# Value-slot indexing in the attention product, wait thresholds, and the per-period ordering of work on TensorE, ScalarE and VectorE in the fused cross-attention and FFN kernel

A Trainium2 kernel in raw Bass, reviewed for correctness before it was run.

## The reference

~~~python
import numpy as np
import jax
import jax.numpy as jnp
def _softmax(x, axis=-1):
    return jax.nn.softmax(x, axis=axis)
def _gelu(x):
    return jax.nn.gelu(x, approximate=True)
def _silu(x):
    return jax.nn.silu(x)
def _sigmoid(x):
    return jax.nn.sigmoid(x)
def _layernorm(x, axis=-1, eps=1e-05):
    m = jnp.mean(x, axis=axis, keepdims=True)
    v = jnp.var(x, axis=axis, keepdims=True)
    return (x - m) / jnp.sqrt(v + eps)
def _scatter_add(tgt, idx, src, axis=0):
    return tgt.at[idx].add(src)
def _segment_sum(src, seg, n):
    return jax.ops.segment_sum(src, seg, n)
kernel_name = 'mk_xattn_ffn_d1_seqx_r8_e0f634'
def setup_inputs(seed: int=0):
    np.random.seed(seed)
    _w = jnp.asarray
    def _rec_inputs():
        import jax
        import jax.numpy as jnp
        _rk = jax.random.key(seed)
        x = -0.0002928 + 1 * jax.random.normal(jax.random.fold_in(_rk, 1), (128, 64, 128), jnp.float32)
        _lenS = 64 - jax.random.randint(jax.random.fold_in(_rk, 7), (128,), 0, max(1, 64 // 4) + 1, jnp.int32)
        _lenS2 = 64 - jax.random.randint(jax.random.fold_in(_rk, 8), (128,), 0, max(1, 64 // 4) + 1, jnp.int32)
        _ctx_1024P = jax.random.normal(jax.random.fold_in(_rk, 11), (128, 16, 128), jnp.float32)
        _ctx_1024c = jax.random.dirichlet(jax.random.fold_in(_rk, 511), 0.3 * jnp.ones((16,), jnp.float32), (128, 64))
        _ctx_1024t = jnp.einsum('bsk,bkd->bsd', _ctx_1024c, _ctx_1024P)
        _ctx_1024t = _ctx_1024t * jax.lax.rsqrt(jnp.mean(jnp.square(_ctx_1024t)) + 1e-12) * 0.953939
        ctx_1024 = -1.39393e-06 + 0.999914 * (_ctx_1024t + 0.3 * jax.random.normal(jax.random.fold_in(_rk, 611), (128, 64, 128), jnp.float32))
        _validS = jnp.arange(64)[None, :] < _lenS[:, None]
        _validS2 = jnp.arange(64)[None, :] < _lenS2[:, None]
        _causal = jnp.tril(jnp.ones((64, 64), dtype=bool))
        mask_BxS2_bf0 = jnp.logical_not(jnp.ones((128, 64), dtype=bool))
        return (x, ctx_1024, mask_BxS2_bf0)
    x, ctx_1024, mask_BxS2_bf0 = _rec_inputs()
    def _L0_xattn_setup():
        import jax, jax.numpy as jnp
        import numpy as np
        DIM = 128
        HEADS = 16
        DIM_HEAD = 64
        INNER = HEADS * DIM_HEAD
        B, N = (2, 256)
        SCALE = DIM_HEAD ** (-0.5)
        key = jax.random.key(seed)
        ks = jax.random.split(key, 9)
        s_in = 1.0 / np.sqrt(DIM)
        s_inner = 1.0 / np.sqrt(INNER)
        return {'q': jax.random.normal(ks[0], (B, N, DIM), jnp.float32), 'k': jax.random.normal(ks[1], (B, N, DIM), jnp.float32), 'v': jax.random.normal(ks[2], (B, N, DIM), jnp.float32), 'Wq': jax.random.normal(ks[3], (DIM, INNER), jnp.float32) * s_in, 'Wk': jax.random.normal(ks[4], (DIM, INNER), jnp.float32) * s_in, 'Wv': jax.random.normal(ks[5], (DIM, INNER), jnp.float32) * s_in, 'Wo': jax.random.normal(ks[6], (INNER, DIM), jnp.float32) * s_inner, 'bo': jax.random.normal(ks[7], (DIM,), jnp.float32) * s_inner, 'mask': jnp.zeros((B, N), dtype=bool)}
    _L0_xattn_all = _L0_xattn_setup()
    _L0_xattn_in = {k: v for k, v in _L0_xattn_all.items() if k in ('Wq', 'Wk', 'Wv', 'Wo', 'bo')}
    del _L0_xattn_all
    def _L0_ffn_setup():
        import jax, jax.numpy as jnp
        import numpy as np
        HIDDEN = 128
        INNER = 512
        def _weight_quant(w):
            scale = 1.0 / jnp.clip(jnp.mean(jnp.abs(w)), 1e-05)
            wq = jnp.clip(jnp.round(w * scale), -1.0, 1.0) / scale
            return w + jax.lax.stop_gradient(wq - w)
        def _act_quant(x):
            scale = 127.0 / jnp.clip(jnp.max(jnp.abs(x), axis=-1, keepdims=True), 1e-05)
            xq = jnp.clip(jnp.round(x * scale), -128.0, 127.0) / scale
            return x + jax.lax.stop_gradient(xq - x)
        def _bitlinear(x, w):
            return jnp.einsum('bsi,oi->bso', _act_quant(x), _weight_quant(w))
        key = jax.random.key(seed)
        k0, k1, k2, k3 = jax.random.split(key, 4)
        x = jax.random.normal(k0, (4, 256, HIDDEN), dtype=jnp.float32)
        w_gate = jax.random.normal(k1, (INNER, HIDDEN), dtype=jnp.float32) / np.sqrt(HIDDEN)
        w_up = jax.random.normal(k2, (INNER, HIDDEN), dtype=jnp.float32) / np.sqrt(HIDDEN)
        w_down = jax.random.normal(k3, (HIDDEN, INNER), dtype=jnp.float32) / np.sqrt(INNER)
        return {'x': x, 'w_gate': w_gate, 'w_up': w_up, 'w_down': w_down}
    _L0_ffn_all = _L0_ffn_setup()
    _L0_ffn_in = {k: v for k, v in _L0_ffn_all.items() if k in ('w_gate', 'w_up', 'w_down')}
    del _L0_ffn_all
    return {'x': x, 'ctx_1024': ctx_1024, 'mask_BxS2_bf0': mask_BxS2_bf0, 'L0_xattn_Wq': _L0_xattn_in['Wq'], 'L0_xattn_Wk': _L0_xattn_in['Wk'], 'L0_xattn_Wv': _L0_xattn_in['Wv'], 'L0_xattn_Wo': _L0_xattn_in['Wo'], 'L0_xattn_bo': _L0_xattn_in['bo'], 'L0_ffn_w_gate': _L0_ffn_in['w_gate'], 'L0_ffn_w_up': _L0_ffn_in['w_up'], 'L0_ffn_w_down': _L0_ffn_in['w_down']}
def reference(x, ctx_1024, mask_BxS2_bf0, L0_xattn_Wq, L0_xattn_Wk, L0_xattn_Wv, L0_xattn_Wo, L0_xattn_bo, L0_ffn_w_gate, L0_ffn_w_up, L0_ffn_w_down):
    import jax
    import jax.numpy as jnp
    def _L0_xattn_ref(q, k, v, Wq, Wk, Wv, Wo, bo, mask):
        import jax, jax.numpy as jnp
        import numpy as np
        DIM = 128
        HEADS = 16
        DIM_HEAD = 64
        INNER = HEADS * DIM_HEAD
        B, N = (2, 256)
        SCALE = DIM_HEAD ** (-0.5)
        b, n, _ = q.shape
        h, d = (HEADS, DIM_HEAD)
        def split_heads(x):
            return x.reshape(b, n, h, d).transpose(0, 2, 1, 3)
        qh = split_heads(q @ Wq)
        kh = split_heads(k @ Wk)
        vh = split_heads(v @ Wv)
        dots = jnp.einsum('bhid,bhjd->bhij', qh, kh) * SCALE
        mask_value = -jnp.finfo(dots.dtype).max
        dots = jnp.where(mask[:, None, None, :], mask_value, dots)
        causal = jnp.triu(jnp.ones((n, n), dtype=bool), k=1)
        dots = jnp.where(causal[None, None, :, :], mask_value, dots)
        attn = jax.nn.softmax(dots, axis=-1)
        out = jnp.einsum('bhij,bhjd->bhid', attn, vh)
        out = out.transpose(0, 2, 1, 3).reshape(b, n, h * d)
        return out @ Wo + bo
    def _L0_ffn_ref(x, w_gate, w_up, w_down):
        import jax, jax.numpy as jnp
        import numpy as np
        HIDDEN = 128
        INNER = 512
        def _weight_quant(w):
            scale = 1.0 / jnp.clip(jnp.mean(jnp.abs(w)), 1e-05)
            wq = jnp.clip(jnp.round(w * scale), -1.0, 1.0) / scale
            return w + jax.lax.stop_gradient(wq - w)
        def _act_quant(x):
            scale = 127.0 / jnp.clip(jnp.max(jnp.abs(x), axis=-1, keepdims=True), 1e-05)
            xq = jnp.clip(jnp.round(x * scale), -128.0, 127.0) / scale
            return x + jax.lax.stop_gradient(xq - x)
        def _bitlinear(x, w):
            return jnp.einsum('bsi,oi->bso', _act_quant(x), _weight_quant(w))
        gate = jax.nn.silu(_bitlinear(x, w_gate))
        up = _bitlinear(x, w_up)
        return _bitlinear(gate * up, w_down)
    x = x + _L0_xattn_ref(_layernorm(x, axis=-1), ctx_1024, ctx_1024, L0_xattn_Wq, L0_xattn_Wk, L0_xattn_Wv, L0_xattn_Wo, L0_xattn_bo, mask_BxS2_bf0)
    x = x + _L0_ffn_ref(_layernorm(x, axis=-1), L0_ffn_w_gate, L0_ffn_w_up, L0_ffn_w_down)
    return x
_drawn_inputs = setup_inputs
def setup_inputs(seed=0):
    import zlib
    import numpy as np
    out = dict(_drawn_inputs(seed))
    spreads = {}
    factors = {}
    for name, (base, spread) in spreads.items():
        noise = np.random.default_rng([zlib.crc32(name.encode()), seed]).standard_normal(out[name].shape)
        drawn = base * np.exp(spread * noise) if base else spread * noise
        out[name] = jnp.asarray(drawn.astype(out[name].dtype))
    for name, factor in factors.items():
        out[name] = (out[name] * factor).astype(out[name].dtype)
    return out
~~~

## The kernel before

This version gave wrong values:

~~~text
output 0 (128, 64, 128): relative error 1.755e-01 (under 2e-2 is asked for); farthest at (65, 62, 121): 0.22445565462112427 for -1.7150589227676392
~~~

Parts that the change does not touch are left out, as marked.

~~~python
import math
from contextlib import ExitStack
import numpy as np
import concourse.bass as bass
from concourse import mybir
F32 = mybir.dt.float32
F32R = mybir.dt.float32r
BF16 = mybir.dt.bfloat16
U8 = mybir.dt.uint8
ALU = mybir.AluOpType
ACT = mybir.ActivationFunctionType
AX = mybir.AxisListType.X
P = 128
FLT_MAX = float(np.finfo(np.float32).max)
ROUND = 1.5 * 2.0**23
EPS_LN = 1e-5
EPS_Q = 1e-5
QMAX = 127.0
def build(nc, x, ctx, mask, wq, wk, wv, wo, bo, w_gate, w_up, w_down, ident, causal, chooser, out):
    B, S, D = x.shape
    INNER = wq.shape[1]
    DH = 64
    H = INNER // DH
    HP = H // 2
    F = w_gate.shape[0]
    FB = F // P
    PAIRS = B * S // P
    TILES = PAIRS
    QB = 4
    R = P // QB
    QUADS = B // QB
    GP = 4
    GROUPS = PAIRS // GP
    BANK = 512
    SCALE = DH ** -0.5
# ... lines 36 to 40 left out
    with ExitStack() as es:
        sb = lambda name, shape, dt=F32: es.enter_context(nc.sbuf_tensor(name, shape, dt))
        sem = lambda name: es.enter_context(nc.semaphore(name))
        ps = lambda name, n: es.enter_context(nc.psum_tensor(name, [P, n * BANK], F32))
# ... lines 45 to 51 left out
        banks = [ps_up[:, 0:BANK], ps_up[:, BANK:], ps_low[:, :], ps_kv[:, :],
                 ps_a[:, :], ps_b[:, :], ps_g[:, :], ps_u[:, :]]
        id_sb = sb("id_sb", [P, P])
        causal_sb = sb("causal_sb", [P, S + R])
# ... lines 56 to 84 left out
        v_rows = [sb(f"v_rows{i}", [P, HP, D]) for i in range(4)]
        vp = [sb(f"vp{i}", [P, 2, HP, D]) for i in range(2)]
        vq = [sb(f"vq{i}", [P, 2, QB, D]) for i in range(2)]
        prob_up = sb("prob_up", [P, H, S])
        prob_low = sb("prob_low", [P, H, R])
        prob_t = sb("prob_t", [P, HP + QB, P])
        row_max = [sb(f"row_max{i}", [P, H]) for i in range(2)]
        row_sum = sb("row_sum", [P, 2, H])
# ... lines 93 to 109 left out
        wo_sb = cut(6).rearrange("p (a d) -> p a d", d=D)
        f_raw = vp[1][:, :, :, :].rearrange("p b a e -> p (b a e)")[:, 0:3 * F].rearrange("p (w f) -> p w f", w=3)
        tern = [hid[:, 0, :], hid[:, 1, :], gated[:, 1, :]]
        ones_sb = xn2[:, 0, :]
# ... lines 114 to 137 left out
        ctxt_ready, xnt_ready, k_ready, v_ready, scores_ready = (sem(n) for n in (
            "ctxt_ready", "xnt_ready", "k_ready", "v_ready", "scores_ready"))
        pt_ready, attn_ready, xqt_ready, gate_ready, up_ready, ht_moved, down_ready = (sem(n) for n in (
            "pt_ready", "attn_ready", "xqt_ready", "gate_ready", "up_ready", "ht_moved", "down_ready"))
        late_ready = sem("late_ready")
        ctxt_evac, xnt_evac, k_evac, v_evac, pt_evac, xqt_evac, exp_done, tanh_done = (sem(n) for n in (
            "ctxt_evac", "xnt_evac", "k_evac", "v_evac", "pt_evac", "xqt_evac", "exp_done", "tanh_done"))
        hq_ready = sem("hq_ready")
        ctlo_ready, biased, max_done, sum_step, ln1_step, xn_ready = (sem(n) for n in (
# ... lines 147 to 152 left out
        HEADS_BY_PARITY = [*range(0, H, 2), *range(1, H, 2)]
        SUM_STEPS, LN1_STEPS, LN2_STEPS, H_STEPS = 4, 5, 12, 10
        V_UNITS = K_UNITS = 8
        N_BANK = (6, 7, 5, 3)
        live = lambda n, back=0: 0 <= n - back < QUADS
        makes_k = lambda n: live(n) and n // 2 + 1 < GROUPS
        fills = lambda n: 0 if not live(n) else V_UNITS + (K_UNITS if makes_k(n) else 0)
        def ln1_pairs(n):
            return [m for m in ([2, 3] if n == 0 else [n + 3]) if live(n) and 2 * m < TILES]
        PERIODS = range(QUADS + 2)
        block = es.enter_context(nc.Block())
        @block.sync
        def _(sp):
            sp.dma_start(mask_u8.rearrange("b (n j) -> b n j", j=S),
                         mask.rearrange("(n b) j -> b n j", b=QB)).then_inc(mask_in, 16)
            sp.dma_start(causal_sb[:], causal).then_inc(small_in, 16)
            sp.dma_start(choose_f[:], chooser).then_inc(small_in, 16)
            sp.dma_start(id_sb[:], ident).then_inc(id_in, 16)
            for w, src in enumerate((wk, wq, wv)):
                sp.dma_start(w_raw[w], src).then_inc(wqkv_in[w], 16)
            def load_x(dst, g, done):
                for q in range(GP):
                    sp.dma_start(dst[:, q, :], tile_rows(x, GP * g + q)).then_inc(done, 16)
            load_x(x_in[0], 0, x_loaded[0])
            sp.dma_start(ctx_in[0][:], ctx_g[0]).then_inc(ctx_loaded[0], 16)
            for w, t in enumerate((w_gate, w_up)):
                sp.dma_start(f_raw[:, w, :].rearrange("p (a d) -> p a d", d=D),
                             t.rearrange("(a p) d -> p a d", p=P)).then_inc(ffn_in, 16)
            sp.dma_start(f_raw[:, 2, :], w_down).then_inc(ffn_in, 16)
            sp.dma_start(wo_sb, wo.rearrange("(a p) e -> p a e", p=P)).then_inc(wo_in, 16)
            sp.dma_start(bo_sb[:], bo.rearrange("(o d) -> o d", o=1).broadcast_to([P, D])).then_inc(bo_in, 16)
            load_x(x_res[0], 0, xres_loaded[0])
            load_x(x_in[1], 1, x_loaded[1])
            sp.dma_start(ctx_in[1][:], ctx_g[1]).then_inc(ctx_loaded[1], 16)
            def load_inputs(g):
                sp.wait_ge(xn_ready, GP * (g - 2) + GP)
                load_x(x_in[g % 2], g, x_loaded[g % 2])
                sp.wait_ge(ctxt_ready, g - 1)
                sp.dma_start(ctx_in[g % 2][:], ctx_g[g]).then_inc(ctx_loaded[g % 2], 16)
            def move_v(n, i):
                c, h2 = i // 2, i % 2
                sp.wait_ge(v_evac, V_UNITS * n + 2 * i + 2)
                for b in range(2):
                    sp.dma_start(vp[c][h2 * S:(h2 + 1) * S, b, :, :],
                                 v_rows[i][b * S:(b + 1) * S, :, :]).then_inc(vp_moved[i], 16)
                for a2 in range(2):
                    h4 = 2 * a2 + h2
                    for b in range(2):
                        sp.dma_start(vq[c][h4 * R:(h4 + 1) * R, b, :, :],
                                     v_rows[i][b * S:b * S + R, QB * a2:QB * a2 + QB, :]).then_inc(vq_moved[i], 16)
            def store(k):
                sp.wait_ge(x2_done, k + 1)
                g = k // GP
                sp.dma_start(tile_rows(out, k), x1[g % 2][:, k % GP, :]).then_inc(stored[g % 2], 16)
            load_inputs(2)
            for n in PERIODS:
                g, r = n // 2, n % 2
                if live(n, 2):
                    for c in range(2):
                        sp.wait_ge(hb_ready, 2 * (n - 2) + c + 1)
                        sp.wait_ge(down_ready, n - 2)
                        sp.dma_start_transpose(hid_t[:, c, :, :], hid_b[:, c, :]).then_inc(ht_moved, 16)
                if makes_k(n) and r == 1:
                    sp.wait_ge(x1_done, 2 * g)
                    load_x(x_res[(g + 1) % 2], g + 1, xres_loaded[(g + 1) % 2])
                if live(n):
                    sp.wait_ge(attn_ready, n)
                    for i in range(4):
                        move_v(n, i)
                if live(n) and r == 1 and g + 3 < GROUPS:
                    load_inputs(g + 3)
                if live(n, 2):
                    for c in range(2):
                        store(2 * (n - 2) + c)
            for i in range(2):
                sp.wait_ge(stored[i], 16 * GP * (GROUPS // 2))
        @block.tensor
        def _(pe):
            mm = nc.tensor.matmul
            pe.wait_ge(mask_step, 2)
            for k in range(4):
                mm(banks[k], choose[:], mask_bf[:, k * BANK:(k + 1) * BANK],
                   start=True, stop=True).then_inc(maskrow_ready, 1)
            def transpose_ctx(par, dst):
                for k in range(GP):
                    t = nc.tensor.transpose(dst[:, k * P:(k + 1) * P], ctx_in[par][:, k, :], id_sb[:])
                t.then_inc(ctxt_ready, 1)
            def transpose_x(par, dst):
                for k in range(GP):
                    t = nc.tensor.transpose(dst[:, k * P:(k + 1) * P], xn[par][:, k, :], id_sb[:])
                t.then_inc(xnt_ready, 1)
            def transpose_weights(w):
                pe.wait_ge(wqkv_in[w], 16)
                for half in range(2):
                    if w < 2:
                        pe.wait_ge(bias_done, 2 * (2 * w + half) + 2)
                    for k in range(4):
                        a = 4 * half + k
                        t = nc.tensor.transpose(banks[2 * w + half][:, k * P:(k + 1) * P],
                                                w_raw[w][:, a * P:(a + 1) * P], id_sb[:])
                    t.then_inc(wt_ready, 1)
# ... lines 254 to 260 left out
            for par in range(2):
                r = slice(DH * par, DH * par + DH)
                for half in range(2):
                    for k in range(4):
                        a = 4 * half + k
                        t = mm(banks[2 * par + half][:, k * P:(k + 1) * P], w_t[0][r, a, :], w_t[1][r, a, :],
                               start=True, stop=True)
                    t.then_inc(m_ready, 1)
            def k_unit(h, par, dst):
                hi, lo = m_hi[:, h % 2, h // 2, :], m_lo[:, h % 2, h // 2, :]
                mm(dst, hi, ct_hi[par][:], start=True, stop=False)
                mm(dst, hi, ct_lo[par][:], start=False, stop=False)
                mm(dst, lo, ct_hi[par][:], start=False, stop=True).then_inc(k_ready, 1)
            def v_unit(p, u, dst):
                h2, half = u // 2, u % 2
                hi, lo = (w[:, h2, 4 * half:4 * half + 4, :].rearrange("p a e -> p (a e)") for w in (n_hi, n_lo))
                par, cols = p // GP % 2, slice(p % GP * P, p % GP * P + P)
                mm(dst, ct_hi[par][:, cols], hi, start=True, stop=False)
                mm(dst, ct_hi[par][:, cols], lo, start=False, stop=False)
                mm(dst, ct_lo[par][:, cols], hi, start=False, stop=True).then_inc(v_ready, 1)
            pe.wait_ge(ctlo_ready, 1)
            for n, h in enumerate(HEADS_BY_PARITY):
# ... lines 283 to 286 left out
                if n == 4:
                    pe.wait_ge(wt_evac, 6)
                    pe.wait_ge(xn_ready, GP)
                    transpose_x(0, ps_a)
                if n == 8:
                    pe.wait_ge(absum_done, 3)
                    pe.wait_ge(const_set, 3)
                    mm(ps_low[:, 0:3], ones_sb, f_sum, start=True, stop=True).then_inc(mean_ready, 1)
                if n >= 4:
                    pe.wait_ge(k_evac, n - 3)
                k_unit(h, 0, banks[(6, 7, 0, 1)[n % 4]])
            def rest_of_setup():
# ... lines 299 to 303 left out
                pe.wait_ge(wo_in, 16)
                pe.wait_ge(k_evac, H)
                pe.wait_ge(m_lo_done, 4)
                for par in range(2):
                    r = slice(DH * par, DH * par + DH)
                    for half in range(2):
                        for k in range(4):
                            a = 2 * k + half
                            t = mm(banks[N_BANK[2 * par + half]][:, k * P:(k + 1) * P], w_t[2][r, a, :], wo_sb[r, a, :],
                                   start=True, stop=True)
                        t.then_inc(n_ready, 1)
                pe.wait_ge(xnt_evac, 1)
                for a in range(HP):
                    t = mm(ps_a[:, 0:D], w_t[2][:, a, :], wo_sb[:, a, :], start=(a == 0), stop=(a == HP - 1))
                t.then_inc(nsum_ready, 1)
                pe.wait_ge(n_lo_done, 1)
                transpose_ternary(0, ps_g)
                pe.wait_ge(n_lo_done, 2)
                transpose_ternary(1, ps_u)
                pe.wait_ge(nsum_done, 1)
                transpose_ternary(2, ps_a)
            def fill(n, i):
                if i >= fills(n):
                    return
                if i == 0:
                    pe.wait_ge(biased, 2 * n + 1)
                elif i == 2:
                    pe.wait_ge(biased, 2 * n + 2)
                elif i >= 4:
                    wait_copied(n, i - 4)
                elif i == 3 and n:
                    wait_copied(n - 1, fills(n - 1) - 1)
                if n == 0 and i < 4:
                    pe.wait_ge(n_lo_done, 4 if i == 3 else i + 1)
                if i < V_UNITS:
                    v_unit(2 * n + i // 4, i % 4, banks[i % 4])
                else:
                    if i == V_UNITS and n % 2 == 0:
                        pe.wait_ge(ctlo_ready, n // 2 + 2)
                    k_unit(8 * (n % 2) + i - V_UNITS, (n // 2 + 1) % 2, banks[i % 4])
            def wait_copied(n, i):
                if i < V_UNITS:
                    pe.wait_ge(v_evac, V_UNITS * n + i + 1)
                else:
                    pe.wait_ge(k_evac, H + K_UNITS * n + i - V_UNITS + 1)
            def scores(n):
                g, r0, par = n // 2, n % 2, n // 2 % 2
                if r0 == 0:
                    pe.wait_ge(k_evac, H * g + H)
                    pe.wait_ge(xnt_evac, g + 1)
                if n == 0:
                    pe.wait_ge(mean_done, 1)
                else:
                    wait_copied(n - 1, fills(n - 1) - 3)
                for half in range(2):
                    for r in range(QB):
                        rows = slice(2 * r0 * P + r * R, 2 * r0 * P + r * R + R)
                        key = (r0 * QB + r) * S
                        t = mm(ps_up[r * R:(r + 1) * R, half * BANK:(half + 1) * BANK], xn_t[par][:, rows],
                               kp[par][:, half * 8:half * 8 + 8, key:key + S], start=True, stop=True)
                t.then_inc(scores_ready, 1)
                if n:
                    wait_copied(n - 1, fills(n - 1) - 2)
                for r in range(QB):
                    rows = slice((2 * r0 + 1) * P + r * R, (2 * r0 + 1) * P + r * R + R)
                    key = (r0 * QB + r) * S
                    t = mm(ps_low[r * R:(r + 1) * R, :], xn_t[par][:, rows],
                           kp[par][:, :, key:key + R], start=True, stop=True)
                t.then_inc(scores_ready, 1)
            def attend(n):
                pe.wait_ge(pt_evac, 3 * n + 3)
                for i in range(4):
                    pe.wait_ge(vp_moved[i], 32 * n + 32)
                    pe.wait_ge(vq_moved[i], 64 * n + 64)
                if n:
                    pe.wait_ge(x1_done, n)
                    pe.wait_ge(xqt_evac, n)
                for a in range(HP):
                    for r in range(QB):
                        t = mm(ps_a[r * R:(r + 1) * R, 0:D], prob_t[:, a, r * R:(r + 1) * R], vp[r // 2][:, r % 2, a, :],
                               start=(a == 0), stop=(a == HP - 1))
                for a in range(QB):
                    for r in range(QB):
                        t = mm(ps_a[r * R:(r + 1) * R, D:2 * D], prob_t[:, HP + a, r * R:(r + 1) * R],
                               vq[r // 2][:, r % 2, a, :], start=(a == 0), stop=(a == QB - 1))
                t.then_inc(attn_ready, 1)
            def turn(n):
                g = n // 2
                if not makes_k(n):
                    return
                if n >= 2:
                    pe.wait_ge(h_step, H_STEPS * (n - 2) + 4)
                if n == 0:
                    pe.wait_ge(tern_evac, 2)
                if n == 1:
                    pe.wait_ge(latesum_done, 2)
                if n % 2 == 0:
                    pe.wait_ge(ctx_loaded[(g + 1) % 2], 16 * ((g + 1) // 2 + 1))
                    transpose_ctx((g + 1) % 2, ps_u)
                else:
                    pe.wait_ge(xn_ready, GP * (g + 2))
                    transpose_x((g + 1) % 2, ps_u)
            def down(n):
                pe.wait_ge(ht_moved, 32 * n + 32)
                for c in range(2):
                    for k in range(FB):
                        t = mm(ps_b[:, c * D:(c + 1) * D], hid_t[:, c, k, :], wd_t[:, k, :], start=(k == 0), stop=(k == FB - 1))
                t.then_inc(down_ready, 1)
            def late(n):
                if n == 0:
                    pe.wait_ge(n_lo_done, 3)
                    pe.wait_ge(nsum_done, 1)
                pe.wait_ge(laterep_done, n // 2 + 1)
                mm(ps_b[:, 2 * D:3 * D], late_rep[:, n % 2 * QB:n % 2 * QB + QB, :].rearrange("p b i -> p (b i)"), n_sum[:],
                   start=True, stop=True).then_inc(late_ready, 1)
            def transpose_xq(n):
                for c in range(2):
                    pe.wait_ge(xq_ready, 2 * n + c + 1)
                    t = nc.tensor.transpose(ps_a[:, (2 + c) * D:(3 + c) * D], xq[:, c, :], id_sb[:])
                t.then_inc(xqt_ready, 1)
            def gate_up(n, c):
                if c == 0:
                    pe.wait_ge(xqt_evac, n + 1)
# ... lines 427 to 430 left out
                else:
                    pe.wait_ge(h_step, H_STEPS * n + 1)
                mm(ps_g[:, :], xq_t[:, c, :], wg_t[:], start=True, stop=True).then_inc(gate_ready, 1)
                if c == 0:
                    if makes_k(n + 1):
                        if (n + 1) % 2 == 0:
                            pe.wait_ge(latesum_done, (n + 1) // 2 + 2)
                        else:
                            pe.wait_ge(xnt_evac, (n + 1) // 2 + 2)
                else:
                    pe.wait_ge(h_step, H_STEPS * n + 2)
                mm(ps_u[:, :], xq_t[:, c, :], wu_t[:], start=True, stop=True).then_inc(up_ready, 1)
            def prob_transposes(n, part):
                flat = (prob_low if part == 2 else prob_up)[:, :, :].rearrange("p h j -> p (h j)")
# ... lines 445 to 448 left out
                        pe.wait_ge(x2_done, 2 * (n - 2) + 2)
                else:
                    pe.wait_ge(pt_evac, 3 * n + part)
                for k in range(4):
                    a = 4 * (part % 2) + k
                    t = nc.tensor.transpose(ps_b[:, k * P:(k + 1) * P], flat[:, a * P:(a + 1) * P], id_sb[:])
                t.then_inc(pt_ready, 1)
            for n in PERIODS:
                if live(n):
                    scores(n)
                if n == 0:
                    rest_of_setup()
                if live(n, 1):
                    attend(n - 1)
                fill(n, 0)
                fill(n, 1)
                turn(n)
                fill(n, 2)
                fill(n, 3)
                if live(n, 2):
                    down(n - 2)
                if live(n):
                    late(n)
                fill(n, 4)
                fill(n, 5)
                if live(n, 1):
                    transpose_xq(n - 1)
                fill(n, 6)
                if live(n, 1):
                    gate_up(n - 1, 0)
                fill(n, 7)
                fill(n, 8)
                if live(n):
                    prob_transposes(n, 0)
                fill(n, 9)
                fill(n, 10)
                if live(n):
                    prob_transposes(n, 1)
                fill(n, 11)
                if live(n, 1):
                    gate_up(n - 1, 1)
                fill(n, 12)
                if live(n):
                    prob_transposes(n, 2)
                fill(n, 13)
                fill(n, 14)
                fill(n, 15)
        @block.scalar
        def _(act):
            copy = lambda dst, src, **kw: nc.scalar.activation(dst, src, ACT.Copy, **kw)
            flat = lambda t: t.rearrange("p a d -> p (a d)")
            def take_ctx(g, src):
                act.wait_ge(ctxt_ready, g + 1)
                copy(ct_hi[g % 2][:], src[:, :]).then_inc(ctxt_evac, 1)
            def take_weights(w):
                for half in range(2):
                    act.wait_ge(wt_ready, 2 * w + half + 1)
                    copy(flat(w_t[w][:, 4 * half:4 * half + 4, :]), banks[2 * w + half]).then_inc(wt_evac, 1)
            take_weights(0)
            take_weights(1)
            take_ctx(0, ps_g)
            take_weights(2)
            for k in range(4):
                act.wait_ge(m_ready, k + 1)
                copy(flat(m_hi[:, k // 2, 4 * (k % 2):4 * (k % 2) + 4, :]), banks[k], scale=SCALE).then_inc(m_hi_done, 1)
# ... lines 514 to 516 left out
            def take_k(par, h, n, bank):
                act.wait_ge(k_ready, n)
                copy(kp[par][:, h, :], banks[bank]).then_inc(k_evac, 1)
            for n, h in enumerate(HEADS_BY_PARITY):
                if n == 4:
                    take_x(0, ps_a)
                take_k(0, h, n + 1, (6, 7, 0, 1)[n % 4])
            def exponential(n, c):
# ... lines 525 to 527 left out
            def rest_of_setup():
# ... lines 529 to 534 left out
                act.wait_ge(nsum_ready, 1)
                copy(n_sum[:], ps_a[:, 0:D], scale=1.0 / (S * R)).then_inc(nsum_done, 1)
                take_ternary(0, wg_t[:, :], ps_g[:, :])
                take_ternary(1, wu_t[:, :], ps_u[:, :])
                take_ternary(2, flat(wd_t[:, :, :]), ps_a[:, :])
            def take(n, i):
                if i >= fills(n):
                    return
# ... lines 543 to 552 left out
            def take_turn(n):
                if makes_k(n):
                    if n % 2 == 0:
                        take_ctx(n // 2 + 1, ps_u)
                    else:
                        take_x(n // 2 + 1, ps_u)
            def round_hid(n, c):
                act.wait_ge(h_step, H_STEPS * n + 9)
                copy(hid[:, c, :], hid[:, c, :], scale=qs3[:, c:c + 1], bias=ROUND).then_inc(hq_ready, 1)
            def take_xq(n):
                act.wait_ge(xqt_ready, n + 1)
                copy(xq_t[:, :, :].rearrange("p c i -> p (c i)"), ps_a[:, 2 * D:4 * D], bias=-ROUND).then_inc(xqt_evac, 1)
            def tanh(n, c):
                act.wait_ge(gate_ready, 2 * n + c + 1)
                act.wait_ge(ln2_step, LN2_STEPS * n + 11)
                nc.scalar.activation(gated[:, c, :], ps_g[:, :], ACT.Tanh, scale=g_half[:, c:c + 1]).then_inc(tanh_done, 1)
            def take_probs(n, part):
                act.wait_ge(pt_ready, 3 * n + part + 1)
                copy(flat(prob_t[:, 4 * part:4 * part + 4, :]), ps_b[:, :]).then_inc(pt_evac, 1)
            for n in PERIODS:
                if n == 0:
                    rest_of_setup()
                if live(n, 2):
                    round_hid(n - 2, 0)
                    round_hid(n - 2, 1)
                take(n, 0)
                take(n, 1)
                if live(n):
                    exponential(n, 0)
                take_turn(n)
                take(n, 2)
                if live(n):
                    exponential(n, 1)
                take(n, 3)
                take(n, 4)
                take(n, 5)
                if live(n, 1):
                    take_xq(n - 1)
                take(n, 6)
                if live(n, 1):
                    tanh(n - 1, 0)
                take(n, 7)
                take(n, 8)
                if live(n):
                    take_probs(n, 0)
                take(n, 9)
                take(n, 10)
                if live(n):
                    take_probs(n, 1)
                take(n, 11)
                if live(n, 1):
                    tanh(n - 1, 1)
                take(n, 12)
                if live(n):
                    take_probs(n, 2)
                take(n, 13)
                take(n, 14)
                take(n, 15)
        @block.vector
        def _(dve):
            v = nc.vector
            v.memset(ones_sb, 1.0).then_inc(const_set, 1)
            v.memset(neg_half[:], -0.5).then_inc(const_set, 1)
            v.memset(neg_round[:], -ROUND).then_inc(const_set, 1)
            flat = lambda t: t.rearrange("p a d -> p (a d)")
            dve.wait_ge(mask_in, 16)
            v.tensor_copy(mask_bf, mask_u8).then_inc(mask_step, 1)
            dve.wait_ge(small_in, 32)
            v.tensor_copy(choose[:], choose_f[:]).then_inc(mask_step, 1)
            n_bank = BANK // S
            for k in range(4):
                dve.wait_ge(maskrow_ready, k + 1)
                masked = banks[k].rearrange("p (n j) -> p n j", j=S)
                quads = slice(k * n_bank, (k + 1) * n_bank)
                v.scalar_tensor_tensor(bias_up[:, quads, :], masked, -FLT_MAX,
                                       causal_sb[:, 0:S].rearrange("p (o j) -> p o j", o=1).broadcast_to([P, n_bank, S]),
# ... lines 629 to 643 left out
            def ln1_apply(m):
                g = m // 2
                dve.wait_ge(rstd1_done, m + 1)
                for c in range(2):
                    q = 2 * (m % 2) + c
                    v.tensor_scalar(xn[g % 2][:, q, :], x_in[g % 2][:, q, :], mv1[:, c, 0:1], rs1[:, c:c + 1],
                                    ALU.subtract, ALU.mult).then_inc(xn_ready, 1)
            def split_ctx(g, src):
                dve.wait_ge(ctxt_evac, g + 1)
                v.tensor_tensor(ct_lo[g % 2][:], src[:, :], ct_hi[g % 2][:].bitcast(F32), ALU.subtract).then_inc(ctlo_ready, 1)
# ... lines 654 to 658 left out
            def m_low(k):
                dve.wait_ge(m_hi_done, k + 1)
                half = slice(4 * (k % 2), 4 * (k % 2) + 4)
                low_part(m_lo[:, k // 2, half, :], banks[k], m_hi[:, k // 2, half, :], SCALE, m_lo_done)
            ln1_stats(0)
            ln1_apply(0)
            split_ctx(0, ps_g)
            ln1_stats(1)
            m_low(0)
# ... lines 668 to 692 left out
            def rest_of_setup():
                for k in range(4):
                    dve.wait_ge(n_hi_done, k + 1)
                    half = slice(4 * (k % 2), 4 * (k % 2) + 4)
                    low_part(n_lo[:, k // 2, half, :], banks[N_BANK[k]], n_hi[:, k // 2, half, :], 1.0, n_lo_done)
            def shift_scores(n):
                dve.wait_ge(scores_ready, 2 * n + 1)
# ... lines 700 to 715 left out
            def first_residual(n):
                g, cols = n // 2, slice(2 * (n % 2), 2 * (n % 2) + 2)
                x1_n = x1[g % 2][:, cols, :]
                if g >= 2:
                    dve.wait_ge(stored[g % 2], 16 * GP * (g // 2))
                dve.wait_ge(attn_ready, n + 1)
                dve.wait_ge(late_added, n + 1)
                v.tensor_tensor(x1_n, ps_a[:, 0:2 * D].rearrange("p (c d) -> p c d", d=D), x_res[g % 2][:, cols, :],
                                ALU.add).then_inc(x1_done, 1)
                dve.wait_ge(x1_done, n + 1)
# ... lines 726 to 731 left out
                v.tensor_scalar(ve2[:], mv2[:, :, 1], EPS_LN, None, ALU.add).then_inc(ln2_step, 1)
            def quantise_x(n):
                g, f = n // 2, LN2_STEPS * n
                x1_n = x1[g % 2][:, 2 * (n % 2):2 * (n % 2) + 2, :]
# ... lines 736 to 753 left out
                v.scalar_tensor_tensor(h_scale[:], g_half[:], ws[:, 1:2], clip2[:], ALU.mult, ALU.mult).then_inc(ln2_step, 1)
            def gate_hid(n, c):
                f = H_STEPS * n + 2 * c
                dve.wait_ge(tanh_done, 2 * n + c + 1)
# ... lines 758 to 760 left out
                if n:
                    dve.wait_ge(hb_ready, 2 * (n - 1) + c + 1)
                v.tensor_tensor(hid[:, c, :], gated[:, c, :], ps_u[:, :], ALU.mult).then_inc(h_step, 1)
            def scale_hid(n):
                f = H_STEPS * n
# ... lines 766 to 776 left out
                v.tensor_scalar(o_scale[:], clip3[:], ws[:, 2:3], 1.0 / QMAX, ALU.mult, ALU.mult).then_inc(h_step, 1)
            def second_residual(n):
                dve.wait_ge(down_ready, n + 1)
                dve.wait_ge(h_step, H_STEPS * n + 10)
                for c in range(2):
                    o = x1[n // 2 % 2][:, 2 * (n % 2) + c, :]
                    v.scalar_tensor_tensor(o, ps_b[:, c * D:(c + 1) * D], o_scale[:, c:c + 1], o,
                                           ALU.mult, ALU.add).then_inc(x2_done, 1)
            def add_late(n):
                g = n // 2
                o = x_res[g % 2][:, 2 * (n % 2) + 1, :]
                dve.wait_ge(late_ready, n + 1)
                dve.wait_ge(xres_ready, g + 1)
                v.scalar_tensor_tensor(o, ps_b[:, 2 * D:3 * D], unseen[:, n:n + 1], o, ALU.mult, ALU.add).then_inc(late_added, 1)
            for n in PERIODS:
                if live(n):
                    shift_scores(n)
                if n == 0:
                    rest_of_setup()
                if live(n, 1):
                    first_residual(n - 1)
                pairs = ln1_pairs(n)
                if pairs:
                    ln1_stats(pairs[0])
                if live(n):
                    sum_rows(n, 0)
                if live(n, 1):
                    quantise_x(n - 1)
                if live(n):
                    sum_rows(n, 1)
                    invert_sums(n)
                if makes_k(n) and n % 2 == 0:
                    split_ctx(n // 2 + 1, ps_u)
                if live(n, 1):
                    gate_hid(n - 1, 0)
                if live(n, 2):
                    second_residual(n - 2)
                if live(n):
                    add_late(n)
                if pairs:
                    ln1_apply(pairs[0])
                if live(n, 1):
                    gate_hid(n - 1, 1)
                    scale_hid(n - 1)
                for m in pairs[1:]:
                    ln1_stats(m)
                    ln1_apply(m)
        @block.gpsimd
        def _(pool):
            p = nc.gpsimd
            def rstd(dst, src, done):
                p.tensor_tensor(dst[:], src[:], neg_half[:], ALU.pow).then_inc(done, 1)
            def residual(g):
                pool.wait_ge(xres_loaded[g % 2], 16 * GP * (g // 2 + 1))
                p.tensor_tensor(x_res[g % 2][:], x_res[g % 2][:],
                                bo_sb[:].rearrange("p (o d) -> p o d", o=1).broadcast_to([P, GP, D]),
                                ALU.add).then_inc(xres_ready, 1)
            def spread_late(g):
                pool.wait_ge(latesum_done, g + 1)
                if g:
                    pool.wait_ge(late_ready, 2 * g)
                p.tensor_copy(late_rep[:], late_sum[g % 2][:].rearrange("p (b o) -> p b o", o=1)
                              .broadcast_to([P, 2 * QB, R])).then_inc(laterep_done, 1)
            def rstd1(m):
# ... lines 841 to 850 left out
            for n in PERIODS:
# ... lines 852 to 868 left out
                if live(n):
                    pool.wait_ge(sum_step, SUM_STEPS * n + 4)
                    for half in range(2):
                        heads = slice(8 * half, 8 * half + 8)
                        p.tensor_tensor(prob_up[:, heads, :], prob_up[:, heads, :],
                                        rows(row_rec[:, 0, heads], 8, S), ALU.mult).then_inc(normed, 1)
                    p.tensor_tensor(prob_low[:], prob_low[:], rows(row_rec[:, 1, :], H, R), ALU.mult).then_inc(normed, 1)
                for m in ln1_pairs(n)[1:]:
                    rstd1(m)
                if n % 2 == 1 and makes_k(n):
                    residual(g + 1)
                    spread_late(g + 1)
_INS = ["x", "ctx_1024", "mask_BxS2_bf0", "L0_xattn_Wq", "L0_xattn_Wk", "L0_xattn_Wv", "L0_xattn_Wo",
        "L0_xattn_bo", "L0_ffn_w_gate", "L0_ffn_w_up", "L0_ffn_w_down"]
def kernel(**inputs):
# ... lines 884 to 890 left out
    S = inputs["x"].shape[1]
    R = S // 2
# ... lines 893 to 896 left out
    for name, a in arrays.items():
        args.append(nc.dram_tensor(name, a.shape, mybir.dt.from_np(a.dtype), kind="ExternalInput").ap())
    out = nc.dram_tensor("out", inputs["x"].shape, F32, kind="ExternalOutput").ap()
# ... lines 900 to 903 left out
~~~

## The change

The change makes `attend` read each head pair's value rows from the slot where the folded weights N placed them, so that probabilities and values belong to the same heads. It lets the first half of the scores start once half of a group's K heads have been evacuated, and it drops waits for zero. It also moves the transposes of the quantised activations, the second gate/up product, the quantisation and the context split earlier in each period, to shorten the chain from attention through the FFN.

~~~diff
--- before.py
+++ after.py
@@ -209,15 +209,17 @@
                 g, r = n // 2, n % 2
                 if live(n, 2):
                     for c in range(2):
                         sp.wait_ge(hb_ready, 2 * (n - 2) + c + 1)
-                        sp.wait_ge(down_ready, n - 2)
+                        if live(n, 3):
+                            sp.wait_ge(down_ready, n - 2)
                         sp.dma_start_transpose(hid_t[:, c, :, :], hid_b[:, c, :]).then_inc(ht_moved, 16)
                 if makes_k(n) and r == 1:
                     sp.wait_ge(x1_done, 2 * g)
                     load_x(x_res[(g + 1) % 2], g + 1, xres_loaded[(g + 1) % 2])
                 if live(n):
-                    sp.wait_ge(attn_ready, n)
+                    if n:
+                        sp.wait_ge(attn_ready, n)
                     for i in range(4):
                         move_v(n, i)
                 if live(n) and r == 1 and g + 3 < GROUPS:
                     load_inputs(g + 3)
@@ -348,15 +350,17 @@
                     pe.wait_ge(k_evac, H + K_UNITS * n + i - V_UNITS + 1)
             def scores(n):
                 g, r0, par = n // 2, n % 2, n // 2 % 2
                 if r0 == 0:
-                    pe.wait_ge(k_evac, H * g + H)
+                    pe.wait_ge(k_evac, H * g + H // 2)
                     pe.wait_ge(xnt_evac, g + 1)
                 if n == 0:
                     pe.wait_ge(mean_done, 1)
                 else:
                     wait_copied(n - 1, fills(n - 1) - 3)
                 for half in range(2):
+                    if r0 == 0 and half == 1:
+                        pe.wait_ge(k_evac, H * g + H)
                     for r in range(QB):
                         rows = slice(2 * r0 * P + r * R, 2 * r0 * P + r * R + R)
                         key = (r0 * QB + r) * S
                         t = mm(ps_up[r * R:(r + 1) * R, half * BANK:(half + 1) * BANK], xn_t[par][:, rows],
@@ -379,9 +383,9 @@
                     pe.wait_ge(x1_done, n)
                     pe.wait_ge(xqt_evac, n)
                 for a in range(HP):
                     for r in range(QB):
-                        t = mm(ps_a[r * R:(r + 1) * R, 0:D], prob_t[:, a, r * R:(r + 1) * R], vp[r // 2][:, r % 2, a, :],
+                        t = mm(ps_a[r * R:(r + 1) * R, 0:D], prob_t[:, a, r * R:(r + 1) * R], vp[r // 2][:, r % 2, 4 * (a % 2) + a // 2, :],
                                start=(a == 0), stop=(a == HP - 1))
                 for a in range(QB):
                     for r in range(QB):
                         t = mm(ps_a[r * R:(r + 1) * R, D:2 * D], prob_t[:, HP + a, r * R:(r + 1) * R],
@@ -469,25 +473,25 @@
                     down(n - 2)
                 if live(n):
                     late(n)
                 fill(n, 4)
+                if live(n, 1):
+                    transpose_xq(n - 1)
                 fill(n, 5)
-                if live(n, 1):
-                    transpose_xq(n - 1)
                 fill(n, 6)
                 if live(n, 1):
                     gate_up(n - 1, 0)
                 fill(n, 7)
                 fill(n, 8)
+                fill(n, 9)
                 if live(n):
                     prob_transposes(n, 0)
-                fill(n, 9)
                 fill(n, 10)
+                if live(n, 1):
+                    gate_up(n - 1, 1)
                 if live(n):
                     prob_transposes(n, 1)
                 fill(n, 11)
-                if live(n, 1):
-                    gate_up(n - 1, 1)
                 fill(n, 12)
                 if live(n):
                     prob_transposes(n, 2)
                 fill(n, 13)
@@ -584,25 +588,25 @@
                 if live(n):
                     exponential(n, 1)
                 take(n, 3)
                 take(n, 4)
+                if live(n, 1):
+                    take_xq(n - 1)
                 take(n, 5)
-                if live(n, 1):
-                    take_xq(n - 1)
                 take(n, 6)
                 if live(n, 1):
                     tanh(n - 1, 0)
                 take(n, 7)
                 take(n, 8)
+                take(n, 9)
                 if live(n):
                     take_probs(n, 0)
-                take(n, 9)
                 take(n, 10)
+                if live(n, 1):
+                    tanh(n - 1, 1)
                 if live(n):
                     take_probs(n, 1)
                 take(n, 11)
-                if live(n, 1):
-                    tanh(n - 1, 1)
                 take(n, 12)
                 if live(n):
                     take_probs(n, 2)
                 take(n, 13)
@@ -797,23 +801,22 @@
                     first_residual(n - 1)
                 pairs = ln1_pairs(n)
                 if pairs:
                     ln1_stats(pairs[0])
+                if live(n, 1):
+                    quantise_x(n - 1)
+                if makes_k(n) and n % 2 == 0:
+                    split_ctx(n // 2 + 1, ps_u)
                 if live(n):
                     sum_rows(n, 0)
-                if live(n, 1):
-                    quantise_x(n - 1)
-                if live(n):
                     sum_rows(n, 1)
                     invert_sums(n)
-                if makes_k(n) and n % 2 == 0:
-                    split_ctx(n // 2 + 1, ps_u)
-                if live(n, 1):
-                    gate_hid(n - 1, 0)
                 if live(n, 2):
                     second_residual(n - 2)
                 if live(n):
                     add_late(n)
+                if live(n, 1):
+                    gate_hid(n - 1, 0)
                 if pairs:
                     ln1_apply(pairs[0])
                 if live(n, 1):
                     gate_hid(n - 1, 1)
~~~

## The check

The check is the build for the chip, then a run in the instruction-level simulator with its race detector on. The run must end, and the outputs must be finite and agree with the reference within bounds. The ways it can end:

A. it passes
B. a data race: two accesses to the same memory (SBUF, PSUM or DRAM) that nothing orders, a PSUM bank conflict among them
C. a semaphore race: a wait that different increments can meet, or an increment or clear that is not ordered with a wait and can change what the wait sees
D. deadlock or hang: instructions wait on each other for ever, whether the build finds the cycle, the simulator stops, or the run times out
E. NaN or inf turns up in an output or on the way
F. wrong values: finite, but they differ from the reference by more than the check allows
G. a read of memory that was never written or still holds another tile's data, or an access out of bounds
H. the build refuses the kernel: no space, an operand or instruction that the hardware rules do not allow, or a check of the builder such as low-precision accumulation
I. the chip stops the program with an error

## The review, before the run

**Value indexing.** Setup writes N with `a = 2 * k + half` into column `k` of the bank for `half`. Slot `4*half + k` therefore holds head pair `2k + half`, and pair `a` sits in slot `4*(a % 2) + a//2`. The new index is exactly that inverse.

The `vq` path was already consistent: slot `4*a2 + k` is head `4k + 2*a2 + h2`, and `h4 = 2*a2 + h2`. The N sum does not depend on order. The old error, farthest at row 62 (a query that uses `vp`), fits this cause, so the values should now be right.

**Scores, K data.** For `g >= 1`, `H*g + H//2` means heads 0–7 are evacuated, because even periods produce heads 0–7. For `g = 0` the setup order is 0,2,…,14,1,3,…, so a count of 8 covers only the even heads. PE already waited `k_evac >= 12` before unit 15 (`pe.wait_ge(k_evac, n - 3)`), and twelve units cover heads 0–7. The reads of `kp` are safe.

**Scores, PSUM bank at n = 0.** Setup unit `n` goes to `banks[(6, 7, 0, 1)[n % 4]]`.
- Unit 14 lands in `banks[0]`, which is `ps_up[:, 0:BANK]`. Unit 15 lands in `banks[1]`.
- ScalarE reads bank 0 in `take_k` and raises `k_evac` from 14 to 15.
- `scores(0)` with `half == 0` writes that same bank on all four quadrants.
- The old wait of 16 covered this read. PE now holds only `k_evac >= 12` from program order, the new wait of 8, `xnt_evac >= 1` (raised before setup unit 4's copy) and `mean_done >= 1`.
- `mean_done` follows the small product issued at unit 8. The lines that raise it are not shown, but nothing visible ties it to unit 14.
- The wait for 16 comes only before `half == 1`, after four matmuls have written bank 0.

Nothing orders ScalarE's read of head 13's K against those writes. Unit 15 and a 512-column copy take similar time, so real overlap is plausible.

For later groups `wait_copied(n - 1, fills(n - 1) - 3)` covers unit 13, and through it unit 12. Banks 0 and 1 are free there.

**ps_b, periods 2 to 31.** PE runs `down(n-2)` into columns `0:2D`, then `late(n)` into `2D:3D` of the same bank. Previously VectorE ran `gate_hid(n-1, 0)` before `second_residual(n-2)`. Its `tanh_done` wait chained back to `gate_up(n-1, 0)`, which PE issues after `late(n)`.

`second_residual` now comes first and waits only for `down_ready` and `h_step`. Its read of `ps_b` is unordered with the write by `late(n)`. Columns are disjoint, but the Trainium skill's page "PSUM — Partial Sum Buffer" says two engines in one bank and quadrant collide whatever the address. This is a second exposure.

**Deadlock.** PE and ScalarE were moved alike:
- `transpose_xq`/`take_xq` follow unit 4.
- Probability part 0 follows unit 9.
- Second gate/tanh follows unit 10.

`gate_up(n-1, 1)` needs VectorE's first gate step. That step now follows `second_residual` and `add_late`, whose PE producers `down` and `late` are issued earlier in the period. `split_ctx` needs `turn` and `take_turn`, neither of which depends on `sum_rows(n)`. No cycle found.

**Safe.**
- The skipped waits were for zero (`down_ready` at n = 2, `attn_ready` at n = 0).
- `ps_a`: `attend` still waits on `x1_done` and `xqt_evac`, and `xq_ready` follows `first_residual`.
- `ct_lo` reuse is ordered by `ctxt_evac`, after `turn`.
- `vp_moved` 32 and `vq_moved` 64 per period match two and four DMAs of 16.
- Shapes and dtypes are unchanged.

**Least trust.** The wait `pe.wait_ge(k_evac, H * g + H // 2)` at n = 0: it counts heads, but the old wait also freed bank 0.

A 0.13, B 0.74, C 0.03, D 0.04, E 0.01, F 0.03, G 0.01, H 0.01, I 0.00

Forecast: B.

## The result

The version failed with a data race.

~~~text
PsumBankConflict: PSUM bank conflict (core 0): Activation READ(ps_up) and the earlier PE WRITE(ps_up) both use PSUM bank 0, partitions 0-31, and nothing orders them: the earlier instruction is PE instruction #102 and engine Activation is only synchronized with PE instructions through #98. Two engines may not access one 2048-byte PSUM bank within the same 32-partition quadrant at the same time, reads included and whether or not their bytes overlap (here partitions 0-31 on PE and 0-127 on Activation): the bank is one single-ported RAM per partition and the hardware does not arbitrate. On trn2 the NEFF runs to completion and NRT reports TRAINIUM_NC_ERROR_TYPE_PSUM_COLLISION (NRT_EXEC_COMPLETED_WITH_ERR, code 1004), a colliding read can return corrupted data and a colliding Activation or DVE write is mostly dropped; measured for every pairing of a PE write, an Activation read or write and a DVE read or write in one block, clean across quadrants and across banks. Order the two with a semaphore wait, or put them on different banks. (neuron-cc's scheduler fences such pairs, in a pass concourse does not run; Tile serializes the accesses to each PSUM bank.)
Prior Instruction I-1637 :  PE Matmult wait:S[mean_done]>=1 out=[dt.float32@ps_up_set:[[1024, 32], [1, 512]]] in=[dt.float32@kp0_set:[[8192, 128], [512, 8], [1, 64]], dt.float32@xn_t0_set:[[512, 128], [1, 32]]] start_tensor_calc=True stop_tensor_calc=True tile_size=(128, 32) tile_position=(0, 0) 
Current Instruction I-7639 : ACT Activation wait:S[k_ready]>=15 out=[dt.float32@kp0_set+6656:[[8192, 128], [1, 512]]] in=[dt.float32@ps_up_set:[[1024, 128], [1, 512]], 0, 1, 0] func=ActivationFunctionType.Copy  update:S[k_evac]++1
~~~

## The repair

A later version passed the same check. Against the failing version:

~~~diff
--- before.py
+++ after.py
@@ -345,26 +345,26 @@
                     k_unit(8 * (n % 2) + i - V_UNITS, (n // 2 + 1) % 2, banks[i % 4])
             def wait_copied(n, i):
                 if i < V_UNITS:
                     pe.wait_ge(v_evac, V_UNITS * n + i + 1)
                 else:
                     pe.wait_ge(k_evac, H + K_UNITS * n + i - V_UNITS + 1)
             def scores(n):
                 g, r0, par = n // 2, n % 2, n // 2 % 2
                 if r0 == 0:
-                    pe.wait_ge(k_evac, H * g + H // 2)
+                    pe.wait_ge(k_evac, H * g + (H // 2 if g else H))
                     pe.wait_ge(xnt_evac, g + 1)
                 if n == 0:
                     pe.wait_ge(mean_done, 1)
                 else:
                     wait_copied(n - 1, fills(n - 1) - 3)
                 for half in range(2):
-                    if r0 == 0 and half == 1:
+                    if g and r0 == 0 and half == 1:
                         pe.wait_ge(k_evac, H * g + H)
                     for r in range(QB):
                         rows = slice(2 * r0 * P + r * R, 2 * r0 * P + r * R + R)
                         key = (r0 * QB + r) * S
                         t = mm(ps_up[r * R:(r + 1) * R, half * BANK:(half + 1) * BANK], xn_t[par][:, rows],
                                kp[par][:, half * 8:half * 8 + 8, key:key + S], start=True, stop=True)
                 t.then_inc(scores_ready, 1)
                 if n:
                     wait_copied(n - 1, fills(n - 1) - 2)
@@ -463,22 +463,22 @@
                 if n == 0:
                     rest_of_setup()
                 if live(n, 1):
                     attend(n - 1)
                 fill(n, 0)
                 fill(n, 1)
                 turn(n)
                 fill(n, 2)
                 fill(n, 3)
+                if live(n):
+                    late(n)
                 if live(n, 2):
                     down(n - 2)
-                if live(n):
-                    late(n)
                 fill(n, 4)
                 if live(n, 1):
                     transpose_xq(n - 1)
                 fill(n, 5)
                 fill(n, 6)
                 if live(n, 1):
                     gate_up(n - 1, 0)
                 fill(n, 7)
                 fill(n, 8)
~~~

## Which parts matter

Each of these was run through the same check:

- only the part of the repair at lines 354 to 354 (from `pe.wait_ge(k_evac, H * g + H // 2)`) of the failing version: failed with a data race ("PsumBankConflict: PSUM bank conflict (core 0): DVE READ(ps_b) and the earlier PE WRITE(ps_b) both use PSUM bank 5, partitions 0-31, and nothing orders them: the earlier instruction is PE instruction #430 and engine DVE is only synchronized with PE instructions through #429. Two engines may not access one 2048-byte PSUM bank within the same 32-partition quadrant at the same time, reads included and whether or not their bytes overlap (here partitions 0-127 on PE and 0-127 on DVE): the bank is one single-ported RAM per partition and the hardware does not ar")
- only the part of the repair at lines 361 to 361 (from `if r0 == 0 and half == 1:`) of the failing version: failed with a data race ("RaceCondition: Single-core race (core 0) / READ(kp0) without proper synchronization with prior op WRITE(kp0) which is Activation instruction #25, but this READ is only synchronized with Activation instructions through #24. / Prior Instruction I-7634 : ACT Activation wait:S[k_ready]>=13 out=[dt.float32@kp0_set+4608:[[8192, 128], [1, 512]]] in=[dt.float32@ps_g_set:[[512, 128], [1, 512]], 0, 1, 0] func=ActivationFunctionType.Copy  update:S[k_evac]++1")
- only the part of the repair at lines 472 to 475 (from `if live(n, 2):`) of the failing version: failed with a data race, as before
- the repair without its part at lines 354 to 354 (from `pe.wait_ge(k_evac, H * g + H // 2)`) of the failing version: failed with a data race ("RaceCondition: Single-core race (core 0) / READ(kp0) without proper synchronization with prior op WRITE(kp0) which is Activation instruction #25, but this READ is only synchronized with Activation instructions through #24. / Prior Instruction I-7634 : ACT Activation wait:S[k_ready]>=13 out=[dt.float32@kp0_set+4608:[[8192, 128], [1, 512]]] in=[dt.float32@ps_g_set:[[512, 128], [1, 512]], 0, 1, 0] func=ActivationFunctionType.Copy  update:S[k_evac]++1")
- the repair without its part at lines 361 to 361 (from `if r0 == 0 and half == 1:`) of the failing version: passed the check
- the repair without its part at lines 472 to 475 (from `if live(n, 2):`) of the failing version: failed with a data race ("PsumBankConflict: PSUM bank conflict (core 0): DVE READ(ps_b) and the earlier PE WRITE(ps_b) both use PSUM bank 5, partitions 0-31, and nothing orders them: the earlier instruction is PE instruction #430 and engine DVE is only synchronized with PE instructions through #429. Two engines may not access one 2048-byte PSUM bank within the same 32-partition quadrant at the same time, reads included and whether or not their bytes overlap (here partitions 0-127 on PE and 0-127 on DVE): the bank is one single-ported RAM per partition and the hardware does not ar")

## Why

**The first fault.** Setup unit `n` writes K into `banks[(6, 7, 0, 1)[n % 4]]`. For unit 14, `14 % 4` is 2, so the bank is `banks[0]`, which is `ps_up[:, 0:BANK]`. Unit 14 is head 13, because `HEADS_BY_PARITY` lists eight even heads and then 1, 3, 5, 7, 9, 11, 13. The tool's ScalarE instruction matches: `wait:S[k_ready]>=15`, and the destination offset 6656 is 13 * 512.

After unit 15, PE reaches `scores(0)`. The changed `pe.wait_ge(k_evac, H * g + H // 2)` asks for 8. PE had already waited for 12 before unit 15 (`pe.wait_ge(k_evac, n - 3)`). The shown waits on `xnt_evac` and `mean_done` do not cover head 13's copy either, and the report finds no order.

So the `half == 0` products may write bank 0 while ScalarE still has to read head 13 from it. In the reported run the PE write is the earlier of the two. ScalarE is synchronized through PE #98 and the write is #102. That distance fits the three products of unit 15 and then the first score product. The wait for 16 stands only before `half == 1`, after four products have written bank 0.

The old wait for all 16 heads had two uses: it made `kp` complete, and it showed that banks 0 and 1 were free. For later groups `wait_copied(n - 1, fills(n - 1) - 3)` does the second job.

**The second fault, hidden behind the first.** On PE, `late(n)` wrote `ps_b[:, 2 * D:3 * D]` straight after `down(n - 2)`. On VectorE, the change put `second_residual(n - 2)` ahead of `gate_hid(n - 1, 0)`. Before that, the `tanh_done` wait in `gate_hid` led back to `gate_up(n - 1, 0)`, which PE issues after `late(n)`. Afterwards `second_residual` itself waits only for `down_ready` and `h_step`, and neither covers the `late` product. The run with line 354 alone shows it: DVE is synchronized through PE #429 and the conflicting write is #430. That fits the last `down` product followed by the `late` product.

**What the repair does.**
- Line 354 asks for all 16 evacuations in group 0 and keeps `H * g + H // 2` for later groups. It is needed. Without it the repair fails on a read of `kp0` against the copy to offset 4608, which is head 9, unit 12. That message differs because the repaired line 361 drops the wait for 16 in group 0, so PE goes on to `half == 1` knowing of only 12 copies.
- Lines 472 to 475 put `late(n)` before `down(n - 2)`, so `down_ready` is raised after the `late` product. Without them the repair fails on `ps_b`; alone they leave the first fault.
- Line 361 is not needed. The repair without it passed, since it only removes a repeated wait. Alone it makes matters worse.

Lines 354 and 472 to 475 together are therefore enough. Both add real order between the accesses; neither merely silences the check. The new order on `ps_b` also leaves `add_late` safe: it follows `second_residual` on VectorE, which has waited for `down`. For `n >= 1`, `late(n)` follows `attend(n - 1)`, which waits for `pt_evac` to reach `3 * n`.

**Not settled.** The new slot index `4 * (a % 2) + a // 2` stays in the version that passed, and it inverts `a = 2 * k + half` in setup. It was not run by itself, so no run shows that it alone mends the earlier wrong values. The other moves of work remain in the passing version and were not run apart.

## On a chip

Both faults can do harm on a chip: the Trainium skill's page "PSUM — Partial Sum Buffer" says that two engines in one bank and quadrant are not arbitrated, raise an error with status 1004, and give colliding readers mostly wrong data, even at disjoint columns. By the code, a score product that finishes before the copy also replaces part of head 13's K in bank 0, so that `kp` would hold scores without any collision in time.

## The review in hindsight

The review was right in letter and cause. The deciding step was to map the setup units onto banks with numbers ("Unit 14 lands in `banks[0]`, which is `ps_up[:, 0:BANK]`") and then to list what PE knew at `scores(0)`: 12 from program order, the new wait of 8, `xnt_evac` and `mean_done`. That separated the two uses of the old wait, data in `kp` and a free bank. The tool's message names the same copy and the same write.

It also found the `ps_b` conflict between `late(n)` and `second_residual`, by asking which wait of `gate_hid` had covered it before the move. The run with line 354 alone confirms that it stands by itself.

It closed the `kp` reads correctly, counting 12 units for heads 0–7; for heads 8–15 the wait for 16 before `half == 1` does the work, which its paragraph on K data does not name. The runs with the repaired line 361 but without line 354 show that this second wait was needed while the first asked for 8. No real flaw is found in the argument.

## What to carry to other kernels

When a wait threshold is lowered, list everything the old value proved, among it data ready to read and PSUM banks whose last reader had finished. Do this separately for the first trip, where setup code may use the same banks in another order. When an instruction moves earlier on one engine, look for waits of its former predecessors that ordered it against other engines, and compare PSUM accesses by bank and quadrant, not by columns. After mending one reported race, check the other moved accesses too: here the report named one of two.
